# A change to a kernel

A Trainium2 kernel in raw Bass for eight cores. Each change is traced through the code before it is run; then its result is given, and at the end why.

## The inputs

From the reference program:

~~~python
kernel_name = 'mk_prb_d1_jaxref_1024_92bada'
def setup_inputs(seed: int = 0):
    np.random.seed(seed)
    _w = jnp.asarray
    def _L0_attn_setup():
        import jax, jax.numpy as jnp
        import numpy as np
        import math
        NEG_INF = -1e+38
        def wkv_scan(w, u, k, v):
            B, T, C = k.shape
            def step(carry, kv_t):
                a, b, pp = carry
                kt, vt = kv_t
                ww = u + kt
                q = jnp.maximum(pp, ww)
                e1 = jnp.exp(pp - q)
                e2 = jnp.exp(ww - q)
                y = (e1 * a + e2 * vt) / (e1 * b + e2)
                ww2 = pp + w
                q2 = jnp.maximum(ww2, kt)
                e1b = jnp.exp(ww2 - q2)
                e2b = jnp.exp(kt - q2)
                return ((e1b * a + e2b * vt, e1b * b + e2b, q2), y)
            init = (jnp.zeros((B, C), k.dtype), jnp.zeros((B, C), k.dtype), jnp.full((B, C), NEG_INF, k.dtype))
            kT = jnp.swapaxes(k, 0, 1)
            vT = jnp.swapaxes(v, 0, 1)
            _, ys = jax.lax.scan(step, init, (kT, vT))
            return jnp.swapaxes(ys, 0, 1)
        key = jax.random.key(seed)
        B, T, C = (16, 1024, 1024)
        k1, k2, k3, k4 = jax.random.split(key, 4)
        x = jax.random.normal(k1, (B, T, C), dtype=jnp.float32)
        scale = 0.02
        Wk = jax.random.normal(k2, (C, C), dtype=jnp.float32) * scale
        Wr = jax.random.normal(k3, (C, C), dtype=jnp.float32) * scale
        Wo = jax.random.normal(k4, (C, C), dtype=jnp.float32) * scale
        h = np.arange(C, dtype=np.float64)
        decay_speed = -5.0 + 8.0 * (h / (C - 1)) ** (0.7 + 1.3 * 1)
        zigzag = ((np.arange(C) + 1) % 3 - 1) * 0.5
        time_first = np.ones(C) * math.log(0.3) + zigzag
        return {'x': x, 'Wk': Wk, 'Wr': Wr, 'Wo': Wo, 'time_decay': jnp.asarray(decay_speed, dtype=jnp.float32), 'time_first': jnp.asarray(time_first, dtype=jnp.float32)}
    _L0_attn_in = _L0_attn_setup()
    def _L0_ffn_setup():
        import jax, jax.numpy as jnp
        import numpy as np
        DIM = 1024
        HIDDEN = 3072
        SCALE = 1.0 / 127.0
        def _dequant(w_int, dtype):
            return w_int.astype(dtype) * jnp.asarray(SCALE, dtype)
        key = jax.random.key(seed)
        k_x, k_g, k_u, k_d = jax.random.split(key, 4)
        x = jax.random.normal(k_x, (4, 2048, DIM), dtype=jnp.float32)
        w_gate = jax.random.randint(k_g, (HIDDEN, DIM), -127, 128, dtype=jnp.int32)
        w_up = jax.random.randint(k_u, (HIDDEN, DIM), -127, 128, dtype=jnp.int32)
        w_down = jax.random.randint(k_d, (DIM, HIDDEN), -127, 128, dtype=jnp.int32)
        return {'x': x, 'w_gate': w_gate, 'w_up': w_up, 'w_down': w_down}
    _L0_ffn_in = _L0_ffn_setup()
    _d = {
        "L0_attn_x": _L0_attn_in["x"],
        "L0_attn_Wk": _L0_attn_in["Wk"],
        "L0_attn_Wr": _L0_attn_in["Wr"],
        "L0_attn_Wo": _L0_attn_in["Wo"],
        "L0_attn_time_decay": _L0_attn_in["time_decay"],
        "L0_attn_time_first": _L0_attn_in["time_first"],
        "L0_ffn_w_gate": _L0_ffn_in["w_gate"],
        "L0_ffn_w_up": _L0_ffn_in["w_up"],
        "L0_ffn_w_down": _L0_ffn_in["w_down"],
    }
    _x0 = _d["L0_attn_x"]
    _d["L0_attn_x"] = jax.random.normal(jax.random.fold_in(jax.random.key(seed), 1), (8, 4096, 1024), dtype=_x0.dtype)
    del _x0
    return _d
~~~

## The kernel

This version passes the check below. Parts that the changes do not touch are left out, as marked.

~~~python
import numpy as np
import concourse.bass as bass
import concourse.mybir as mybir
from concourse.bass_utils import run_bass_kernel_spmd
from contextlib import ExitStack
F32 = mybir.dt.float32
BF16 = mybir.dt.bfloat16
F16 = mybir.dt.float16
I32 = mybir.dt.int32
Act = mybir.ActivationFunctionType
Alu = mybir.AluOpType
AX = mybir.AxisListType.X
NCORE = 8
T = 4096
C = 1024
HID = 3072
D = 128
TC = 512
NCH = T // TC
G = C // D
HG = HID // D
NT = TC // D
R = 4
NX = 4
# ... lines 25 to 45 stand in the diff
RING_END = []
for kind0, i0 in SLOTS:
# ... lines 48 to 62 stand in the diff
    gu_hbm = nc.dram_tensor("w_gu", [HG, D, 2048], I32, kind="ExternalInput").ap()
    kr_hbm = nc.dram_tensor("w_kr", [G, D, 2048], F32, kind="ExternalInput").ap()
    wd_hbm = nc.dram_tensor("w_dn", [D, 2, HG * 512], I32, kind="ExternalInput").ap()
    wo_hbm = nc.dram_tensor("w_o", [D, 2, G * 512], F32, kind="ExternalInput").ap()
# ... lines 67 to 81 stand in the diff
        names += [f"wd{i}" for i in range(8)] + ["wo0", "wo1", "xd0", "xd1"]
        for name in names:
            sem[name] = es.enter_context(nc.semaphore(name))
        def sb(name, shape, dt):
            return es.enter_context(nc.sbuf_tensor(name, shape, dt)).ap()
        tdt = sb("tdt", [D, G], F32)
        tft = sb("tft", [D, G], F32)
        etd = sb("etd", [D, G], F32)
        wv = sb("wv", [D, G], F32)
        ewv = sb("ewv", [D, G], F32)
        euv = sb("euv", [D, G], F32)
        eps_t = sb("eps_t", [D, 1], F32)
        nm = [sb(f"nm{i}", [D, G], F32) for i in range(2)]
        esb = sb("esb", [D, G], F32)
        kmax = sb("kmax", [D, G], F32)
        stt = sb("stt", [D, G, 2], F32)
        bnst = [sb(f"bnst{i}", [D, 12], F32) for i in range(2)]
        mv = [sb(f"mv{i}", [D, 2], F32) for i in range(2)]
        lnv = [sb(f"lnv{i}", [D, 1], F32) for i in range(2)]
        rstd = [sb(f"rstd{i}", [D, 1], F32) for i in range(2)]
        nbias = [sb(f"nbias{i}", [D, 1], F32) for i in range(2)]
        ones_t = sb("ones_t", [D, D], F16)
        ident = sb("ident", [D, D], F16)
        wd_bf = sb("wd_bf", [D, 2, HG * 512], BF16)
        wo_bf = sb("wo_bf", [D, 2, G * 512], BF16)
        ring = [sb(f"ring{i}", [D, 2048], BF16) for i in range(R)]
# ... lines 108 to 128 stand in the diff
            if NX <= l < 2 * NX:
                return sem[f"xa{l - NX}"], 16
            return sem[f"xl{l % NX}"], 16 * max(1, l // NX)
        def loaded(n):
            if n < NS:
# ... lines 134 to 140 stand in the diff
            c, j = i // 8, i % 8
            t0 = c * TC + (j % NT) * D
            return t0, (j // NT) * 512
        with nc.Block() as blk:
# ... lines 145 to 152 stand in the diff
                    t0, c0 = out_rows(i)
                    if i >= NXR:
                        sy.wait_ge(sem[f"st{i % NXR}"], 16 * (i // NXR))
                    sy.dma_start(out=xres[i % NXR],
                                 in_=x_hbm[t0:t0 + D, c0:c0 + 512]).then_inc(sem[f"xr{i % NXR}"], 16)
                def out_store(i):
                    t0, c0 = out_rows(i)
                    sy.wait_ge(sem["v_add"], i + 1)
                    sy.dma_start(out=out_hbm[t0:t0 + D, c0:c0 + 512],
                                 in_=xres[i % NXR]).then_inc(sem[f"st{i % NXR}"], 16)
                    if i + 3 < 8 * NCH:
                        res_load(i + 3)
                for l in range(2 * NX):
                    x_load(l)
                sy.dma_start(out=tdt, in_=td_hbm).then_inc(sem["io_td"], 16)
# ... lines 168 to 211 stand in the diff
            def _(gp):
                def wd_block(hg):
                    gp.dma_start(out=wd_bf[:, 0, hg * 512:(hg + 1) * 512],
                                 in_=wd_hbm[:, 0, hg * 512:(hg + 1) * 512]).then_inc(sem[f"wd{hg // 6}"], 16)
                def wo_block(k):
                    gp.dma_start(out=wo_bf[:, 0, k * 1024:(k + 1) * 1024],
                                 in_=wo_hbm[:, 0, k * 1024:(k + 1) * 1024]).then_inc(sem["wo0"], 16)
                def wd_second(k):
                    gp.dma_start(out=wd_bf[:, 1, k * 3072:(k + 1) * 3072],
                                 in_=wd_hbm[:, 1, k * 3072:(k + 1) * 3072]).then_inc(sem[f"wd{4 + k}"], 16)
                def wo_second():
                    gp.dma_start(out=wo_bf[:, 1, :], in_=wo_hbm[:, 1, :]).then_inc(sem["wo1"], 16)
                gp.wait_ge(sem["v_c"], 1)
                gp.affine_select(out=ident, in_=ones_t, pattern=[[1, D]], base=0, channel_multiplier=-1,
                                 compare_op=Alu.is_equal, fill=0.0).then_inc(sem["g_id"], 1)
                gp.wait_ge(sem["xl3"], 16)
                for n in range(NS):
                    if n >= R:
                        gp.wait_ge(*unit_done(n - R))
# ... lines 231 to 237 stand in the diff
                        wo_block(n - NS + 4)
                gp.wait_ge(sem["s_xt"], 2 * NX)
# ... lines 240 to 248 stand in the diff
                    pk, pi = SLOTS[q - 3]
                    if pk == "gu":
                        te.wait_ge(sem["v_h"], pi + 1)
                    elif pk == "kr":
                        te.wait_ge(sem["v_zA"], pi + 1)
                    else:
                        te.wait_ge(sem["s_ev"], pi + 1)
                        te.wait_ge(sem["v_ev"], pi + 1)
                def tr(l):
                    acquire("tr", l)
                    te.wait_ge(sem["s_xt"], l + 1)
                    for cb in range(G):
                        ins = te.matmul(bank("tr", l, cb // 4)[:, (cb % 4) * D:(cb % 4 + 1) * D],
                                        xt[l % 2][:, cb * D:(cb + 1) * D], ident, start=True, stop=True)
                    ins.then_inc(sem["t_tr"], 1)
                def xn_ready(c):
                    if c < 2:
# ... lines 266 to 277 stand in the diff
                                        start=(gc == 0), stop=(gc == G - 1))
                    ins.then_inc(sem[done_a], 1)
                    for gc in range(G):
# ... lines 281 to 296 stand in the diff
                        te.wait_ge(sem[f"wo{half}"], 16 if half else 64)
                    if j == 0:
                        te.wait_ge(sem["v_op"], G * (c + 1) if c else 2 * G - 1)
                    for g in range(G):
                        ins = te.matmul(ps_o[i % 2], outp[c % 2][:, g * TC + tt * D:g * TC + (tt + 1) * D],
                                        wo_bf[:, half, g * 512:(g + 1) * 512], start=False, stop=(g == G - 1))
                    ins.then_inc(sem["t_out"], 1)
                te.wait_ge(sem["g_id"], 1)
                for l in range(NT):
                    tr(l)
                xn_ready(0)
                proj("gu", 0, 0, "t_g", "t_u")
                tr(4)
                proj("gu", 1, 0, "t_g", "t_u")
                tr(5)
                proj("gu", 2, 0, "t_g", "t_u")
                tr(6)
                tr(7)
                proj("kr", 0, 0, "t_k", "t_r")
                xn_ready(1)
                for s in range(1, 2 * G):
                    for i in range(3 * s, 3 * s + 3):
# ... lines 319 to 327 stand in the diff
                        if 1 <= c < NCH - 1:
                            proj("kr", G * (c + 1) + g, c + 1, "t_k", "t_r")
                        out_unit(8 * c + g)
            @blk.scalar
            def _(sc):
                def ln_rstd(l):
                    sc.wait_ge(sem["v_bn"], l + 1)
                    sc.activation(out=lnv[l % 2], in_=mv[l % 2][:, 1:2], func=Act.Ln, bias=eps_t)
                    sc.drain()
# ... lines 337 to 342 stand in the diff
                        sc.wait_ge(sem["t_tr"], l - 1)
                    sc.wait_ge(sem["v_nb"], l + 1)
                    sc.activation(out=xt[l % 2], in_=x_tile(l), func=Act.Identity,
                                  bias=nbias[l % 2], scale=rstd[l % 2]).then_inc(sem["s_xt"], 1)
                def ln_flip(l):
# ... lines 348 to 356 stand in the diff
                    c, t = l // NT, l % NT
                    sc.wait_ge(sem["t_tr"], l + 1)
                    sc.copy(out=xn[c % 2][:, 0:4, t * D:(t + 1) * D],
                            in_=bank("tr", l, 0).rearrange("p (k t) -> p k t", t=D)).then_inc(sem["s_ev"], 1)
                def att_rec(a):
                    sc.wait_ge(sem["v_den"], a + 1)
                    sc.activation(out=den, in_=den, func=Act.Ln)
                    sc.drain()
# ... lines 365 to 370 stand in the diff
                    sc.activation(out=ek, in_=bank("kr", a, 0), func=Act.Exp, bias=nm[c % 2][:, g:g + 1])
                    sc.wait_ge(sem["t_r"], a + 1)
                    sc.activation(out=enr, in_=bank("kr", a, 1), func=Act.Exp,
                                  scale=-1.0).then_inc(sem["s_ek"], 1)
                def gate(i):
                    if i >= 3:
                        sc.wait_ge(sem["v_h"], i - 2)
# ... lines 378 to 383 stand in the diff
                ln_xt(0)
                ln_rstd(2)
                ln_xt(1)
                ln_ev(0)
                ln_rstd(3)
# ... lines 389 to 399 left out
                sc.wait_ge(sem["io_td"], 16)
                sc.activation(out=etd, in_=tdt, func=Act.Exp).then_inc(sem["s_etd"], 1)
                sc.wait_ge(sem["v_w"], 1)
                sc.activation(out=ewv, in_=wv, func=Act.Exp)
                sc.wait_ge(sem["io_tf"], 16)
                sc.activation(out=euv, in_=tft, func=Act.Exp).then_inc(sem["s_ew"], 1)
                gate(0)
                ln_ev(4)
                ln_xt(6)
                gate(1)
                ln_ev(5)
                ln_xt(7)
                gate(2)
                ln_ev(6)
                ln_ev(7)
                att_exp(0)
                for s in range(1, 2 * G):
                    for i in range(3 * s, 3 * s + 3):
                        gate(i)
                    att_rec(s - 1)
# ... lines 420 to 442 stand in the diff
                    ve.wait_ge(*x_landed(l))
                    for k in range(2):
                        ve.bn_stats(out=bnst[l % 2][:, 6 * k:6 * k + 6],
                                    in_=x_tile(l)[:, 512 * k:512 * (k + 1)])
                    ve.drain()
                    ve.bn_aggr(out=mv[l % 2], in_=bnst[l % 2]).then_inc(sem["v_bn"], 1)
                def ln_nb(l):
                    ve.wait_ge(sem["s_rstd"], l + 1)
                    if l >= 2:
                        ve.wait_ge(sem["s_xt"], l - 1)
                    ve.scalar_tensor_tensor(out=nbias[l % 2], in0=mv[l % 2][:, 0:1], scalar=-1.0,
                                            in1=rstd[l % 2], op0=Alu.mult, op1=Alu.mult).then_inc(sem["v_nb"], 1)
                def ln_ev(l):
                    c, t = l // NT, l % NT
                    ve.wait_ge(sem["t_tr"], l + 1)
                    ve.tensor_copy(xn[c % 2][:, 4:8, t * D:(t + 1) * D],
                                   bank("tr", l, 1).rearrange("p (k t) -> p k t", t=D)).then_inc(sem["v_ev"], 1)
                def att_max(a):
                    c, g = KR[a]
                    ve.wait_ge(sem["t_k"], a + 1)
                    ve.reduce_max(kmax[:, g:g + 1], bank("kr", a, 0), axis=AX)
                    ve.drain()
                    ve.scalar_tensor_tensor(out=nm[c % 2][:, g:g + 1], in0=kmax[:, g:g + 1], scalar=-1.0,
                                            in1=nm[(c + 1) % 2][:, g:g + 1],
                                            op0=Alu.mult, op1=Alu.min).then_inc(sem["v_nm"], 1)
                def att_scan(a):
                    g = KR[a][1]
                    ve.wait_ge(sem["s_es"], a + 1)
                    ve.drain()
                    ve.tensor_scalar_mul(SAB[:, :, 0], stt[:, g, :], esb[:, g:g + 1])
                    ve.wait_ge(sem["s_ek"], a + 1)
                    ve.tensor_mul(zA, ek, bank("kr", a, 1)).then_inc(sem["v_zA"], 1)
# ... lines 475 to 479 left out
                def att_den(a):
                    g = KR[a][1]
                    ve.drain()
                    ve.scalar_tensor_tensor(out=den, in0=ek, scalar=euv[:, g:g + 1], in1=SAB[:, 1, 0:TC],
                                            op0=Alu.mult, op1=Alu.add)
                    ve.scalar_tensor_tensor(out=zA, in0=zA, scalar=euv[:, g:g + 1], in1=SAB[:, 0, 0:TC],
                                            op0=Alu.mult, op1=Alu.add)
                    ve.tensor_copy(stt[:, g, :], SAB[:, :, TC])
                    ve.drain()
                    ve.scalar_tensor_tensor(out=den, in0=enr, scalar=1.0, in1=den,
                                            op0=Alu.add, op1=Alu.mult).then_inc(sem["v_den"], 1)
                def att_out(a):
                    c, g = KR[a]
                    ve.wait_ge(sem["s_rec"], a + 1)
                    ve.tensor_mul(outp[c % 2][:, g * TC:(g + 1) * TC], zA, den).then_inc(sem["v_op"], 1)
                def ffn_h(i):
                    c, hg = GU[i]
                    ve.wait_ge(sem["s_sil"], i + 1)
                    ve.wait_ge(sem["t_u"], i + 1)
# ... lines 499 to 504 stand in the diff
                    ve.tensor_add(xres[i % NXR], xres[i % NXR], ps_o[i % 2]).then_inc(sem["v_add"], 1)
                ve.memset(ones_t, 1.0)
                ve.memset(eps_t, EPS)
                ve.memset(nm[1], NM_INIT)
# ... lines 509 to 536 left out
                ffn_h(2)
# ... lines 538 to 540 left out
                for s in range(1, 2 * G):
                    att_scan(s - 1)
                    ffn_h(3 * s)
                    att_den(s - 1)
                    ffn_h(3 * s + 1)
                    ffn_h(3 * s + 2)
                    att_max(s)
                    att_out(s - 1)
                att_scan(2 * G - 1)
# ... lines 550 to 565 stand in the diff
                        if g >= 1:
# ... lines 567 to 578 stand in the diff
           L0_ffn_w_gate, L0_ffn_w_up, L0_ffn_w_down):
    x = np.asarray(L0_attn_x, dtype=np.float32)
    def cols(w, n):
        return np.asarray(w).reshape(n, D, G, D).transpose(0, 3, 2, 1)
# ... lines 583 to 586 left out
    w_gu = np.ascontiguousarray(np.stack([cols(L0_ffn_w_gate, HG), cols(L0_ffn_w_up, HG)], axis=2)
                                .reshape(HG, D, 2048).astype(np.int32))
    w_dn = np.ascontiguousarray(rows(L0_ffn_w_down, HG).astype(np.int32))
# ... lines 590 to 603 left out
~~~

## The check

Each version is built for the chip and then run in the instruction-level simulator with its race detector on. The run must end, and the outputs must be finite and agree with the reference within bounds. A version can fail by a data race, a semaphore race, a deadlock, NaN or inf, wrong values, a read of memory that it has not written, or a refusal by the build. The simulator fills memory that was never written with NaN and refuses most reads of bytes that still belong to an earlier tile.

## Change 1, to the kernel above

~~~diff
--- before.py
+++ after.py
@@ -25,21 +25,18 @@
 NXR = 4
 NM_INIT = 1.0e30
 EPS = 1e-5
+QP = HG // 2
+NPR = NCH // 2 - 1
+PPQ = 14
+CPQ = 6
 GU = [(0, 0), (0, 1), (0, 2), (1, 0), (1, 1), (1, 2)]
 for g0 in range(1, G):
     GU += [(0, 3 * g0), (1, 3 * g0), (0, 3 * g0 + 1), (1, 3 * g0 + 1), (0, 3 * g0 + 2), (1, 3 * g0 + 2)]
-GU += [(c0, h0) for c0 in range(2, NCH) for h0 in range(HG)]
 KR = [(s0 % 2, s0 // 2) for s0 in range(2 * G)] + [(c0, g0) for c0 in range(2, NCH) for g0 in range(G)]
 SLOTS = [("tr", l0) for l0 in range(NT)]
 SLOTS += [("gu", 0), ("tr", 4), ("gu", 1), ("tr", 5), ("gu", 2), ("tr", 6), ("tr", 7), ("kr", 0)]
 for s0 in range(1, 2 * G):
     SLOTS += [("gu", 3 * s0), ("gu", 3 * s0 + 1), ("gu", 3 * s0 + 2), ("kr", s0)]
-for c0 in range(NCH):
-    if c0 >= 2:
-        SLOTS += [("gu", HG * c0 + h0) for h0 in range(HG)]
-    for g0 in range(G):
-        if 1 <= c0 < NCH - 1:
-            SLOTS.append(("kr", G * (c0 + 1) + g0))
 SLOT_AT = {u: q for q, u in enumerate(SLOTS)}
 RING = []
 RING_AT = {}
@@ -48,15 +45,24 @@
     if kind0 == "tr":
         continue
     c0, row0 = GU[i0] if kind0 == "gu" else KR[i0]
-    use0 = 0 if c0 < 2 else c0 - 1
-    if (kind0, row0, use0) not in RING:
-        RING.append((kind0, row0, use0))
+    if (kind0, row0, 0) not in RING:
+        RING.append((kind0, row0, 0))
         RING_END.append(0)
-    n0 = RING.index((kind0, row0, use0))
+    n0 = RING.index((kind0, row0, 0))
     RING_AT[(kind0, i0)] = n0
     RING_END[n0] = i0 + 1
+NS = len(RING)
+for c0 in range(2, NCH):
+    for g0 in range(G):
+        RING_AT[("kr", G * c0 + g0)] = len(RING)
+        RING.append(("kr", g0, c0))
+        RING_END.append(G * c0 + g0 + 1)
+    if c0 % 2 == 0:
+        for h0 in range(HG):
+            RING_AT[("q", QP * (c0 // 2 - 1) + h0 // 2, h0 % 2)] = len(RING)
+            RING.append(("q", h0, c0))
+            RING_END.append(PPQ * (QP * (c0 // 2 - 1) + h0 // 2 + 1))
 NU = len(RING)
-NS = HG + G
 def build_nc():
     nc = bass.Bass("TRN2", target_bir_lowering=False)
     x_hbm = nc.dram_tensor("x_tm", [T, C], F32, kind="ExternalInput").ap()
@@ -67,15 +73,15 @@
     td_hbm = nc.dram_tensor("td_in", [D, G], F32, kind="ExternalInput").ap()
     tf_hbm = nc.dram_tensor("tf_in", [D, G], F32, kind="ExternalInput").ap()
     out_hbm = nc.dram_tensor("out_tm", [T, C], F32, kind="ExternalOutput").ap()
-    gu_bfd = nc.dram_tensor("gu_bfd", [HG, D, 2048], BF16, kind="Internal").ap()
+    gu_bfd = nc.dram_tensor("gu_bfd", [HG, D, 2048], F16, kind="Internal").ap()
     kr_bfd = nc.dram_tensor("kr_bfd", [G, D, 2048], BF16, kind="Internal").ap()
     es = ExitStack()
     with es:
         sem = {}
         names = ["io_td", "io_tf", "s_etd", "v_w", "s_ew", "g_id", "v_c",
-                 "t_tr", "t_g", "t_u", "t_k", "t_r", "t_out",
-                 "s_sil", "s_rstd", "s_xt", "s_ev", "s_es", "s_ek", "s_rec",
-                 "v_bn", "v_nb", "v_ev", "v_nm", "v_h", "v_zA", "v_den", "v_op", "v_add"]
+                 "t_tr", "t_g", "t_u", "t_k", "t_r", "t_out", "t_p", "g_t", "g_s",
+                 "s_sil", "s_rstd", "s_xt", "s_ev", "s_es", "s_ek", "s_rec", "s_cp", "s_sq",
+                 "v_bn", "v_nb", "v_ev", "v_nm", "v_h", "v_zA", "v_den", "v_op", "v_add", "v_cc", "v_hq"]
         names += [f"ldc{i}" for i in range(R)] + [f"ldb{i}" for i in range(R)] + [f"wb{i}" for i in range(R)]
         names += [f"xl{i}" for i in range(NX)] + [f"xa{i}" for i in range(NX)]
         names += [f"xr{i}" for i in range(NXR)] + [f"st{i}" for i in range(NXR)]
@@ -108,21 +114,37 @@
         h_act = [sb(f"h_act{i}", [D, HG * TC], BF16) for i in range(2)]
         outp = [sb(f"outp{i}", [D, G * TC], BF16) for i in range(2)]
         xn = [sb(f"xn{i}", [D, G, TC], F16) for i in range(2)]
-        x_buf = [sb(f"x_buf{i}", [D, C], F32) for i in range(NX)]
-        xt = [sb(f"xt{i}", [D, C], F16) for i in range(2)]
+        x_all = sb("x_all", [D, NX * C], F32)
+        work = sb("work", [D, 5640], F32)
         xres = [sb(f"xres{i}", [D, 512], F32) for i in range(NXR)]
-        silu = [sb(f"silu{i}", [D, TC], F32) for i in range(3)]
-        ek = sb("ek", [D, TC], F32)
-        enr = sb("enr", [D, TC], F32)
-        zA = sb("zA", [D, TC], F32)
-        den = sb("den", [D, TC], F32)
-        SAB = sb("SAB", [D, 2, TC + 4], F32)
+        x_buf = [x_all[:, i * C:(i + 1) * C] for i in range(NX)]
+        x_sum = x_all.bitcast(F16).rearrange("p (k b t) -> p k b t", k=4, b=G // 2)
+        ek, enr, zA, den = [work[:, 512 * i:512 * (i + 1)] for i in range(4)]
+        SAB = work[:, 2048:2048 + 2 * (TC + 4)].rearrange("p (a t) -> p a t", a=2)
+        silu = [work[:, 3080 + 512 * i:3080 + 512 * (i + 1)] for i in range(3)]
+        xt = [work[:, 4616 + 512 * i:4616 + 512 * (i + 1)].bitcast(F16) for i in range(2)]
+        c1b = [work[:, 512 * i:512 * (i + 1)] for i in range(2)]
+        u2b = [work[:, 1024 + 512 * i:1024 + 512 * (i + 1)] for i in range(2)]
+        u3b = [work[:, 2048 + 512 * i:2048 + 512 * (i + 1)] for i in range(2)]
+        sil21 = work[:, 3072:3584]
+        w_sum = [work[:, 3584 + 512 * i:4096 + 512 * i].bitcast(F16).rearrange("p (m j) -> p m j", m=2)
+                 for i in range(4)]
         pair = [[es.enter_context(nc.psum_tensor(f"ps{i}_{m}", [D, 512], F32)).ap() for m in range(2)]
                 for i in range(3)]
         ps_o = [es.enter_context(nc.psum_tensor(f"ps_o{i}", [D, 512], F32)).ap() for i in range(2)]
         x_first = wd_bf[:, 1, 0:2 * NX * C].bitcast(F32)
         def bank(kind, idx, m):
+            if kind == "kr" and idx >= 2 * G:
+                return pair[2 - idx % 2][m]
             return pair[SLOT_AT[(kind, idx)] % 3][m]
+        def bank_x(qd, m):
+            return pair[2 - qd % 2][m]
+        bank_v = pair[0]
+        bank_w = ps_o
+        def row_w(n):
+            return ring[n % R] if RING[n][0] == "kr" else ring[n % R].bitcast(F16)
+        def row_parts(n):
+            return row_w(n).rearrange("p (m k j) -> p m k j", m=2, k=2)
         def x_tile(l):
             return x_first[:, (l - NX) * C:(l - NX + 1) * C] if NX <= l < 2 * NX else x_buf[l % NX]
         def x_landed(l):
@@ -134,7 +156,10 @@
                 return sem[f"ldc{n % R}"], 16 * (n // R + 1)
             return sem[f"ldb{n % R}"], 16 * ((n - NS) // R + 1)
         def unit_done(n):
-            return sem["t_u" if RING[n][0] == "gu" else "t_r"], RING_END[n]
+            return sem[{"gu": "t_u", "kr": "t_r", "q": "t_p"}[RING[n][0]]], RING_END[n]
+        def flips_landed(eng, c):
+            for i in range(2):
+                eng.wait_ge(sem[f"xd{i}"], 32 * (c - 1))
         def wb_done(n):
             return sem[f"wb{n % R}"], 16 * (n // R + 1)
         def out_rows(i):
@@ -145,8 +170,11 @@
             @blk.sync
             def _(sy):
                 def x_load(l):
+                    c = l // NT
                     if l >= 2 * NX:
                         sy.wait_ge(sem["s_xt"], l - NX + 1 if l >= 3 * NX else l - 2 * NX + 1)
+                    if c >= 4 and c % 2 == 0 and l % NT == 0:
+                        sy.wait_ge(sem["t_p"], PPQ * QP * (c // 2 - 1))
                     sy.dma_start(out=x_tile(l),
                                  in_=x_hbm[l * D:(l + 1) * D, :]).then_inc(x_landed(l)[0], 16)
                 def res_load(i):
@@ -168,44 +196,46 @@
                 sy.dma_start(out=tft, in_=tf_hbm).then_inc(sem["io_tf"], 16)
                 for i in range(3):
                     res_load(i)
-                for n in range(NU + R):
-                    if n < NU:
-                        kind, row, use = RING[n]
-                        scr = gu_bfd if kind == "gu" else kr_bfd
-                        if use == 0:
-                            sy.wait_ge(*loaded(n))
-                            sy.dma_start(out=scr[row], in_=ring[n % R]).then_inc(sem[f"wb{n % R}"], 16)
-                            if 12 <= n < 12 + 2 * NX and n % 2 == 0:
-                                x_load(2 * NX + n // 2 - 6)
-                        else:
-                            sy.wait_ge(*unit_done(n - R))
-                            if n - R < NS:
-                                sy.wait_ge(*wb_done(n - R))
-                            if use == 1:
-                                sy.wait_ge(*wb_done(RING.index((kind, row, 0))))
-                            sy.dma_start(out=ring[n % R], in_=scr[row]).then_inc(sem[f"ldb{n % R}"], 16)
-                    m = n - R
-                    if m == NS - 1:
-                        for i in range(7):
-                            out_store(i)
-                    if m < NS:
-                        continue
-                    kind, row, use = RING[m]
-                    c = use + 1
-                    if kind == "kr":
-                        if row >= 1 or c == 2:
-                            out_store(8 * (c - 1) + row - 1)
-                        if c == 2 and row == 0:
-                            x_load(NT * (c + 1))
-                        if c + 1 < NCH and row in (0, 2, 4):
-                            x_load(NT * (c + 1) + row // 2 + 1)
-                    else:
-                        if row == 1:
-                            out_store(8 * (c - 1) + 7)
-                        if row == 20 and c + 2 < NCH:
-                            x_load(NT * (c + 2))
-                for i in range(8 * (NCH - 1), 8 * NCH):
-                    out_store(i)
+                def row_load(n):
+                    kind, row, c = RING[n]
+                    sy.wait_ge(*unit_done(n - R))
+                    sy.dma_start(out=row_w(n), in_=(kr_bfd if kind == "kr" else gu_bfd)[row]
+                                 ).then_inc(sem[f"ldb{n % R}"], 16)
+                for n in range(NS):
+                    kind, row, c = RING[n]
+                    sy.wait_ge(*loaded(n))
+                    sy.dma_start(out=(gu_bfd if kind == "gu" else kr_bfd)[row],
+                                 in_=row_w(n)).then_inc(sem[f"wb{n % R}"], 16)
+                    if 12 <= n < 12 + 2 * NX and n % 2 == 0:
+                        x_load(2 * NX + n // 2 - 6)
+                for i in range(R):
+                    sy.wait_ge(sem[f"wb{i}"], 16 * (NS // R))
+                n = NS
+                while n < NS + R:
+                    row_load(n)
+                    n += 1
+                for c in range(NCH):
+                    if c >= 2 and c % 2 == 0:
+                        out_store(8 * c - 1)
+                        for qd in range(QP):
+                            for r in range(2):
+                                row_load(n)
+                                n += 1
+                    for g in range(G):
+                        if 1 <= c and n < NU:
+                            row_load(n)
+                            n += 1
+                        if g >= 1:
+                            out_store(8 * c + g - 1)
+                        elif c % 2 == 1:
+                            out_store(8 * c - 1)
+                        if c + 2 < NCH and c % 2 == 0:
+                            if c >= 2 and g == 0:
+                                for t in range(NT):
+                                    x_load(NT * (c + 2) + t)
+                            if 2 <= g < 2 + NT:
+                                x_load(NT * (c + 3) + g - 2)
+                out_store(8 * NCH - 1)
                 for i in range(NXR):
                     sy.wait_ge(sem[f"st{i}"], 16 * len(range(i, 8 * NCH, NXR)))
             @blk.gpsimd
@@ -231,7 +261,7 @@
                         gp.wait_ge(*wb_done(n - R))
                     kind, row, use = RING[n]
                     src = gu_hbm if kind == "gu" else kr_hbm
-                    gp.dma_start(out=ring[n % R], in_=src[row]).then_inc(sem[f"ldc{n % R}"], 16)
+                    gp.dma_start(out=row_w(n), in_=src[row]).then_inc(sem[f"ldc{n % R}"], 16)
                     if 4 <= n < 4 + HG:
                         wd_block(n - 4)
                     if n >= NS - 4:
@@ -240,9 +270,56 @@
                 for k in range(4):
                     wd_second(k)
                 wo_second()
+                def w_sums(qd):
+                    na, nb = RING_AT[("q", qd, 0)], RING_AT[("q", qd, 1)]
+                    a, b = row_parts(na), row_parts(nb)
+                    s1, s2, s4 = w_sum[0], w_sum[1], w_sum[2 + qd % 2]
+                    gp.wait_ge(*loaded(nb))
+                    if qd >= 1:
+                        gp.wait_ge(sem["t_p"], PPQ * (qd - 1) + 6)
+                    gp.tensor_tensor(out=s1, in0=b[:, :, 0, :], in1=b[:, :, 1, :],
+                                     op=Alu.add).then_inc(sem["g_s"], 1)
+                    gp.wait_ge(*loaded(na))
+                    gp.wait_ge(sem["g_s"], 4 * qd + 1)
+                    gp.tensor_tensor(out=s2, in0=s1, in1=a[:, :, 0, :],
+                                     op=Alu.subtract).then_inc(sem["g_s"], 1)
+                    gp.tensor_tensor(out=b[:, :, 0, :], in0=a[:, :, 0, :], in1=b[:, :, 0, :],
+                                     op=Alu.subtract).then_inc(sem["g_s"], 1)
+                    gp.wait_ge(sem["g_s"], 4 * qd + 2)
+                    gp.tensor_tensor(out=s4, in0=a[:, :, 1, :], in1=s2,
+                                     op=Alu.subtract).then_inc(sem["g_s"], 1)
+                for p in range(NPR):
+                    c = 2 * p + 2
+                    lo, hi = slice(0, G // 2), slice(G // 2, G)
+                    gp.wait_ge(sem["s_xt"], NT * (c + 2))
+                    flips_landed(gp, c)
+                    flips_landed(gp, c + 1)
+                    if p == 0:
+                        gp.wait_ge(sem["v_h"], 2 * HG)
+                    gp.tensor_tensor(out=x_sum[:, 0], in0=xn[1][:, lo, :], in1=xn[0][:, lo, :],
+                                     op=Alu.subtract).then_inc(sem["g_t"], 1)
+                    gp.wait_ge(sem["g_t"], 4 * p + 1)
+                    gp.tensor_tensor(out=x_sum[:, 1], in0=xn[1][:, hi, :], in1=x_sum[:, 0],
+                                     op=Alu.subtract).then_inc(sem["g_t"], 1)
+                    w_sums(QP * p)
+                    gp.tensor_tensor(out=x_sum[:, 2], in0=xn[1][:, hi, :], in1=xn[1][:, lo, :],
+                                     op=Alu.subtract).then_inc(sem["g_t"], 1)
+                    gp.wait_ge(sem["g_t"], 4 * p + 2)
+                    gp.tensor_tensor(out=x_sum[:, 3], in0=xn[0][:, hi, :], in1=x_sum[:, 1],
+                                     op=Alu.subtract).then_inc(sem["g_t"], 1)
+                    for qd in range(QP * p + 1, QP * (p + 1)):
+                        w_sums(qd)
             @blk.tensor
             def _(te):
                 def acquire(kind, idx):
+                    if kind == "kr" and idx >= 2 * G:
+                        if idx == 2 * G:
+                            te.wait_ge(sem["v_h"], 2 * HG)
+                        c, g = KR[idx]
+                        if c >= 3 and c % 2 == 1 and g < 2:
+                            te.wait_ge(sem["v_hq"], 4 * QP * (c // 2) - (0 if g else 4))
+                        te.wait_ge(sem["v_zA"], idx - 1)
+                        return
                     q = SLOT_AT[(kind, idx)]
                     if q < 3:
                         return
@@ -266,12 +343,11 @@
                         te.wait_ge(sem["s_ev"], NT * (c + 1))
                         te.wait_ge(sem["v_ev"], NT * (c + 1))
                     else:
-                        for i in range(2):
-                            te.wait_ge(sem[f"xd{i}"], 32 * (c - 1))
+                        flips_landed(te, c)
                 def proj(kind, idx, c, done_a, done_b):
                     acquire(kind, idx)
                     n = RING_AT[(kind, idx)]
-                    w = ring[n % R]
+                    w = row_w(n)
                     te.wait_ge(*loaded(n))
                     for gc in range(G):
                         ins = te.matmul(bank(kind, idx, 0), w[:, gc * D:(gc + 1) * D], xn[c % 2][:, gc, :],
@@ -281,16 +357,88 @@
                         ins = te.matmul(bank(kind, idx, 1), w[:, C + gc * D:C + (gc + 1) * D], xn[c % 2][:, gc, :],
                                         start=(gc == 0), stop=(gc == G - 1))
                     ins.then_inc(sem[done_b], 1)
+                def product(out, w, x, start, stop):
+                    for k in range(G // 2):
+                        ins = te.matmul(out, w[:, k * D:(k + 1) * D], x[:, k, :],
+                                        start=(start and k == 0), stop=(stop and k == G // 2 - 1),
+                                        skip_group_check=True)
+                    ins.then_inc(sem["t_p"], 1)
+                def quad(p, k):
+                    qd = QP * p + k
+                    c = 2 * p + 2
+                    na, nb = RING_AT[("q", qd, 0)], RING_AT[("q", qd, 1)]
+                    a, b = row_parts(na), row_parts(nb)
+                    b11, b21, b22 = xn[0][:, 0:G // 2, :], xn[0][:, G // 2:G, :], xn[1][:, G // 2:G, :]
+                    t1, t2, t3, t4 = [x_sum[:, i] for i in range(4)]
+                    s1, s2, s4 = w_sum[0], w_sum[1], w_sum[2 + qd % 2]
+                    xg, xu = bank_x(qd, 0), bank_x(qd, 1)
+                    if k == 0:
+                        flips_landed(te, c + 1)
+                        te.wait_ge(sem["v_zA"], G * (c + 1))
+                    te.wait_ge(*loaded(na))
+                    if qd >= 2:
+                        te.wait_ge(sem["s_sq"], 4 * (qd - 2) + 3)
+                    product(xg, a[:, 0, 0, :], b11, True, False)
+                    if qd >= 2:
+                        te.wait_ge(sem["v_hq"], 4 * (qd - 2) + 3)
+                    product(xu, a[:, 1, 0, :], b11, True, False)
+                    if k == 0:
+                        te.wait_ge(sem["g_t"], 4 * p + 1)
+                    te.wait_ge(sem["g_s"], 4 * qd + 1)
+                    if qd >= 1:
+                        te.wait_ge(sem["v_cc"], CPQ * (qd - 1) + 4)
+                    product(bank_v[0], s1[:, 0, :], t1, True, False)
+                    if k == 0:
+                        te.wait_ge(sem["g_t"], 4 * p + 2)
+                    te.wait_ge(sem["g_s"], 4 * qd + 2)
+                    te.wait_ge(sem["s_cp"], CPQ * qd + 1)
+                    product(xg, s2[:, 0, :], t2, False, False)
+                    te.wait_ge(sem["s_cp"], CPQ * qd + 2)
+                    product(xu, s2[:, 1, :], t2, False, False)
+                    if qd >= 1:
+                        te.wait_ge(sem["v_cc"], CPQ * qd)
+                    product(bank_v[1], s1[:, 1, :], t1, True, False)
+                    if k == 0:
+                        te.wait_ge(sem["g_t"], 4 * p + 3)
+                    te.wait_ge(sem["g_s"], 4 * qd + 3)
+                    te.wait_ge(sem["s_cp"], CPQ * qd + 3)
+                    product(xg, b[:, 0, 0, :], t3, False, False)
+                    te.wait_ge(sem["s_cp"], CPQ * qd + 4)
+                    product(xu, b[:, 1, 0, :], t3, False, False)
+                    if k == 0:
+                        te.wait_ge(sem["v_add"], 8 * c)
+                    product(bank_w[0], a[:, 0, 1, :], b21, True, True)
+                    if k == 0:
+                        te.wait_ge(sem["g_t"], 4 * p + 4)
+                    te.wait_ge(sem["s_cp"], CPQ * qd + 5)
+                    product(xg, b[:, 0, 1, :], t4, False, True)
+                    te.wait_ge(sem["g_s"], 4 * qd + 4)
+                    te.wait_ge(sem["v_cc"], CPQ * qd + 1)
+                    product(bank_v[0], s4[:, 0, :], b22, False, True)
+                    product(bank_w[1], a[:, 1, 1, :], b21, True, True)
+                    te.wait_ge(sem["s_cp"], CPQ * qd + 6)
+                    product(xu, b[:, 1, 1, :], t4, False, True)
+                    te.wait_ge(sem["v_cc"], CPQ * qd + 3)
+                    product(bank_v[1], s4[:, 1, :], b22, False, True)
+                def h_ready(c, left):
+                    if c < 2:
+                        te.wait_ge(sem["v_h"], 2 * HG - left)
+                    else:
+                        te.wait_ge(sem["v_hq"], 4 * QP * (c // 2) - 4 * left)
                 def out_unit(i):
                     c, j = i // 8, i % 8
                     half, tt = j // NT, j % NT
                     if i >= 2:
                         te.wait_ge(sem["v_add"], i - 1)
+                    if c >= 2 and c % 2 == 0 and j < 2:
+                        te.wait_ge(sem["v_cc"], CPQ * QP * (c // 2))
                     for hg in range(HG):
                         if c == 0 and tt == 0 and hg % 6 == 0:
                             te.wait_ge(sem[f"wd{4 * half + hg // 6}"], 16 if half else 96)
-                        if j == 0 and hg in (0, HG - 1):
-                            te.wait_ge(sem["v_h"], HG * max(c + 1, 2) - (1 if hg == 0 else 0))
+                        if j == 0 and hg == 0:
+                            h_ready(c, 1)
+                        if j == 0 and hg == HG - 2:
+                            h_ready(c, 0)
                         te.matmul(ps_o[i % 2], h_act[c % 2][:, hg * TC + tt * D:hg * TC + (tt + 1) * D],
                                   wd_bf[:, half, hg * 512:(hg + 1) * 512], start=(hg == 0), stop=False)
                     if c == 0 and tt == 0:
@@ -319,9 +467,9 @@
                         proj("gu", i, GU[i][0], "t_g", "t_u")
                     proj("kr", s, KR[s][0], "t_k", "t_r")
                 for c in range(NCH):
-                    if c >= 2:
-                        for hg in range(HG):
-                            proj("gu", HG * c + hg, c, "t_g", "t_u")
+                    if c >= 2 and c % 2 == 0:
+                        for k in range(QP):
+                            quad(c // 2 - 1, k)
                     if 1 <= c < NCH - 1:
                         xn_ready(c + 1)
                     for g in range(G):
@@ -337,6 +485,9 @@
                     sc.activation(out=rstd[l % 2], in_=lnv[l % 2], func=Act.Exp,
                                   scale=-0.5).then_inc(sem["s_rstd"], 1)
                 def ln_xt(l):
+                    c = l // NT
+                    if c >= 4 and c % 2 == 0 and l % NT == 0:
+                        sc.wait_ge(sem["t_p"], PPQ * QP * (c // 2 - 1))
                     if l >= 2 * NT + 2:
                         sc.wait_ge(sem[f"xd{l % 2}"], 16 * (l // 2 - NT))
                     elif l >= 2:
@@ -348,9 +499,12 @@
                     c, t = l // NT, l % NT
                     sc.wait_ge(sem["s_xt"], l + 1)
                     if t == 0:
-                        sc.wait_ge(sem["t_u"], HG * (c - 1) if c > 2 else 2 * HG)
-                        if c == 2:
-                            sc.wait_ge(sem["t_r"], 2 * G - 1)
+                        if c < 4:
+                            sc.wait_ge(sem["t_u"], 2 * HG)
+                            sc.wait_ge(sem["t_r"], 2 * G - 1 if c == 2 else 2 * G)
+                        else:
+                            sc.wait_ge(sem["t_p"], PPQ * QP * (c // 2 - 1))
+                            sc.wait_ge(sem["t_r"], G * (c - 1))
                     sc.dma_start(out=xn[c % 2][:, :, t * D:(t + 1) * D], in_=xt[l % 2],
                                  transpose=True).then_inc(sem[f"xd{l % 2}"], 16)
                 def ln_ev(l):
@@ -365,6 +519,8 @@
                     sc.activation(out=den, in_=den, func=Act.Exp, scale=-1.0).then_inc(sem["s_rec"], 1)
                 def att_exp(a):
                     c, g = KR[a]
+                    if c >= 3 and c % 2 == 1 and g == 0:
+                        sc.wait_ge(sem["v_hq"], 4 * QP * (c // 2))
                     sc.wait_ge(sem["v_nm"], a + 1)
                     sc.activation(out=esb[:, g:g + 1], in_=nm[(c + 1) % 2][:, g:g + 1], func=Act.Exp,
                                   bias=nm[c % 2][:, g:g + 1], scale=-1.0).then_inc(sem["s_es"], 1)
@@ -378,6 +534,31 @@
                     sc.wait_ge(sem["t_g"], i + 1)
                     sc.activation(out=silu[i % 3], in_=bank("gu", i, 0), func=Act.Silu,
                                   scale=1.0 / 127.0).then_inc(sem["s_sil"], 1)
+                def quad(qd):
+                    def copied(buf, src, prod):
+                        sc.wait_ge(sem["t_p"], PPQ * qd + prod)
+                        sc.copy(out=buf, in_=src).then_inc(sem["s_cp"], 1)
+                    def silu_of(out, src):
+                        sc.activation(out=out, in_=src, func=Act.Silu,
+                                      scale=1.0 / 127.0).then_inc(sem["s_sq"], 1)
+                    if qd >= 1:
+                        sc.wait_ge(sem["v_hq"], 4 * (qd - 1) + 2)
+                    copied(c1b[0], bank_x(qd, 0), 1)
+                    copied(c1b[1], bank_x(qd, 1), 2)
+                    if qd >= 1:
+                        sc.wait_ge(sem["v_hq"], 4 * qd)
+                    copied(u2b[0], bank_x(qd, 0), 4)
+                    copied(u2b[1], bank_x(qd, 1), 5)
+                    copied(u3b[0], bank_x(qd, 0), 7)
+                    copied(u3b[1], bank_x(qd, 1), 8)
+                    sc.wait_ge(sem["v_cc"], CPQ * qd + 1)
+                    silu_of(u3b[0], u3b[0])
+                    sc.wait_ge(sem["v_cc"], CPQ * qd + 2)
+                    silu_of(c1b[0], c1b[0])
+                    sc.wait_ge(sem["t_p"], PPQ * qd + 10)
+                    silu_of(sil21, bank_x(qd, 0))
+                    sc.wait_ge(sem["v_cc"], CPQ * qd + 4)
+                    silu_of(u2b[0], u2b[0])
                 sc.wait_ge(sem["v_c"], 1)
                 ln_rstd(0)
                 ln_rstd(1)
@@ -420,23 +601,26 @@
                     att_exp(s)
                 att_rec(2 * G - 1)
                 for c in range(NCH):
-                    if c >= 2:
-                        att_rec(G * (c + 1) - 1)
-                        for hg in range(HG):
-                            gate(HG * c + hg)
+                    if c >= 2 and c % 2 == 0:
+                        for k in range(QP):
+                            quad(QP * (c // 2 - 1) + k)
+                    late = 1 - c % 2
                     for g in range(G):
                         a = G * (c + 1) + g
-                        l = NT * (c + 2) + g // 2
+                        l = NT * (c + 2) + g - late
+                        here = c + 2 < NCH and 0 <= g - late < NT
                         if 1 <= c < NCH - 1 and g >= 1:
                             att_rec(a - 1)
-                        if c + 2 < NCH and g % 2 == 0:
+                        if here:
                             ln_rstd(l)
+                        if c + 2 < NCH and 1 <= g - late <= NT:
+                            ln_flip(l - 1)
                         if 1 <= c < NCH - 1:
                             att_exp(a)
-                        if c + 2 < NCH and g % 2 == 0:
+                        if here:
                             ln_xt(l)
-                        if c + 2 < NCH and g % 2 == 1:
-                            ln_flip(l)
+                    if 1 <= c < NCH - 1:
+                        att_rec(G * (c + 2) - 1)
             @blk.vector
             def _(ve):
                 def ln_bn(l):
@@ -499,6 +683,39 @@
                     ve.scalar_tensor_tensor(out=h_act[c % 2][:, hg * TC:(hg + 1) * TC], in0=bank("gu", i, 1),
                                             scalar=1.0 / (127.0 * 127.0), in1=silu[i % 3],
                                             op0=Alu.mult, op1=Alu.mult).then_inc(sem["v_h"], 1)
+                def quad(qd):
+                    k = qd % QP
+                    def h_tile(row, ch):
+                        return h_act[ch][:, (2 * k + row) * TC:(2 * k + row + 1) * TC]
+                    def summed(buf, src):
+                        ve.tensor_add(buf, buf, src).then_inc(sem["v_cc"], 1)
+                    def h_out(row, ch, up, sil):
+                        ve.scalar_tensor_tensor(out=h_tile(row, ch), in0=up, scalar=1.0 / (127.0 * 127.0),
+                                                in1=sil, op0=Alu.mult, op1=Alu.mult).then_inc(sem["v_hq"], 1)
+                    ve.wait_ge(sem["s_cp"], CPQ * qd + 5)
+                    summed(u3b[0], bank_v[0])
+                    ve.wait_ge(sem["t_p"], PPQ * qd + 9)
+                    summed(c1b[0], bank_w[0])
+                    ve.wait_ge(sem["s_cp"], CPQ * qd + 6)
+                    summed(u3b[1], bank_v[1])
+                    ve.wait_ge(sem["t_p"], PPQ * qd + 11)
+                    summed(u2b[0], bank_v[0])
+                    ve.wait_ge(sem["s_sq"], 4 * qd + 1)
+                    ve.wait_ge(sem["v_cc"], CPQ * qd + 3)
+                    h_out(1, 1, u3b[1], u3b[0])
+                    ve.wait_ge(sem["t_p"], PPQ * qd + 12)
+                    summed(c1b[1], bank_w[1])
+                    ve.wait_ge(sem["s_sq"], 4 * qd + 2)
+                    ve.wait_ge(sem["v_cc"], CPQ * qd + 5)
+                    h_out(0, 0, c1b[1], c1b[0])
+                    ve.wait_ge(sem["s_sq"], 4 * qd + 3)
+                    ve.wait_ge(sem["t_p"], PPQ * qd + 13)
+                    h_out(1, 0, bank_x(qd, 1), sil21)
+                    ve.wait_ge(sem["t_p"], PPQ * qd + 14)
+                    summed(u2b[1], bank_v[1])
+                    ve.wait_ge(sem["s_sq"], 4 * qd + 4)
+                    ve.wait_ge(sem["v_cc"], CPQ * qd + 6)
+                    h_out(0, 1, u2b[1], u2b[0])
                 def res_add(i):
                     ve.wait_ge(sem[f"xr{i % NXR}"], 16 * (i // NXR + 1))
                     ve.wait_ge(sem["t_out"], i + 1)
@@ -550,16 +767,15 @@
                 att_den(2 * G - 1)
                 att_out(2 * G - 1)
                 for c in range(NCH):
-                    if c >= 1:
-                        res_add(8 * c - 1)
-                    if c >= 2:
-                        att_out(G * (c + 1) - 1)
-                        for hg in range(HG):
-                            ffn_h(HG * c + hg)
+                    if c >= 2 and c % 2 == 0:
+                        for k in range(QP):
+                            quad(QP * (c // 2 - 1) + k)
+                    late = 1 - c % 2
                     for g in range(G):
                         a = G * (c + 1) + g
-                        l = NT * (c + 2) + g // 2
-                        if c + 2 < NCH and g % 2 == 0:
+                        l = NT * (c + 2) + g - late
+                        here = c + 2 < NCH and 0 <= g - late < NT
+                        if here:
                             ln_bn(l)
                         if 1 <= c < NCH - 1:
                             att_max(a)
@@ -567,12 +783,14 @@
                             res_add(8 * c + g - 1)
                         if 1 <= c < NCH - 1 and g >= 1:
                             att_out(a - 1)
-                        if c + 2 < NCH and g % 2 == 0:
+                        if here:
                             ln_nb(l)
                         if 1 <= c < NCH - 1:
                             att_scan(a)
                             att_den(a)
-                res_add(8 * NCH - 1)
+                    if 1 <= c < NCH - 1:
+                        att_out(G * (c + 2) - 1)
+                    res_add(8 * c + 7)
     return nc
 def kernel(L0_attn_x, L0_attn_Wk, L0_attn_Wr, L0_attn_Wo,
            L0_attn_time_decay, L0_attn_time_first,
~~~

### Trace

1. Hunks in order.
- Constants: `QP=12`, `NPR=3`, `PPQ=14`, `CPQ=6`. GU and SLOTS keep only the first two chunks.
- RING: 32 first-use rows, then per chunk 8 kr rows, plus 24 "q" rows for even chunks.
- `gu_bfd` becomes F16. New semaphores are t_p, g_t, g_s, s_cp, s_sq, v_cc, v_hq.
- SBUF: x_buf and x_sum share `x_all`. ek, enr, zA, den, SAB, silu and xt share `work` with c1b, u2b, u3b, sil21 and w_sum.
- PSUM: kr from index 16 and the quads use pair[2] and pair[1]; bank_v = pair[0]; bank_w = ps_o.
- Sync: new row, x and store order. GpSimd: operand sums. Tensor: 14 products per quad. Scalar: copies and Silu. Vector: sums and h. The LN and attention tails move.

2. Algebra. With A11=a k0, A12=a k1, A21=b k0, A22=b k1, the sums are s1=A21+A22, s2=s1−A11, s4=A12−s2, and b k0 becomes A11−A21. On the x side t1=B12−B11, t2=B22−t1, t3=B22−B12, t4=B21−t2.
- xg holds P1, then U2=P1+s2t2, then U3, then U3+A22·t4=C21.
- bank_v[0] holds P5, then P5+P3. So u3+P5=C22, u2+P5+P3=C12, and c1+bank_w=C11.
- `h_out(1,1)`, `(0,0)`, `(1,0)`, `(0,1)` take these in the right places. Weight sums stay within 508, exact in F16. The values are right.

3. PSUM in quad 0. Products in order: 1 xg, 2 xu, 3 v0, 4 xg, 5 xu, 6 v1, 7 xg, 8 xu, 9 w0, 10 xg, 11 v0, 12 w1, 13 xu, 14 v1.
- The copy of xg after product 1 gives s_cp 1, which product 4 awaits. Product 7 awaits 3, product 10 awaits 5, product 13 awaits 6. Product 11 awaits v_cc 1 and product 14 awaits v_cc 3.
- Each `start=True` owns its bank, so the written bits of a group survive between its products.
- Quad 0 takes pair[2], last used by kr 22; `te.wait_ge(sem["v_zA"], G * (c + 1))` = 24 frees it. Bank_w on the first quad awaits v_add 16. No bank conflict is found.

4. Ring positions. kr for chunk 2 is 32..39, q is 40..63, kr for chunk 3 is 64..71, kr for chunk 4 is 72..79. Sync loads 32..35, then eight more in c=1, reaching 43, so rows 40..43 (quads 0 and 1) are requested before `out_store(15)`. In c=2 it loads 44..67, then 68..75. Row 44 awaits unit 40, whose end is t_p 14, met by quad 0. Row 72 awaits kr of chunk 3, row 4, issued at te c=2, g=4. No cycle appears.

5. x_all. F16 holds 8192 elements = 4·4·512. GpSimd awaits `s_xt` NT·(c+2)=16 before x_sum[0]. The load of tile 16 awaits t_p 168, all 12 quads. Closed both ways.

6. Upper part of work. w_sum covers 3584..5632 words, silu 3080..4616, xt 4616..5640. Writing s4 over xt needs landed flips: chunk 3 requires xd ≥ 64 each, and two flips per parity per chunk give 64. silu is covered by v_h 48. The next write of xt awaits t_p 168. w_sum reuse awaits `PPQ*(qd-1)+6`, after s1 and s2 were consumed; s4 alternates. The cross-core Pool hazard does not arise, since these are same-partition operations, and g_s waits stand between them anyway.

7. Lower part of work: who last used those bytes when scalar's quad(0) writes them?
- c1b[0] = 0..512 = ek, c1b[1] = enr, u2b[0] = 1024..1536 = zA, u2b[1] = 1536..2048 = den, u3b lies over SAB.
- Scalar ends c=1 with `att_rec(G * (c + 2) - 1)` = att_rec(23), which awaits v_den 24. That orders att_den(23)'s reads of ek, enr and SAB before c1b and u3b.
- zA and den have a later reader: vector's `att_out(G * (c + 2) - 1)`, which awaits s_rec 24 and runs `ve.tensor_mul(outp..., zA, den)` with v_op to 24. It can only start after scalar's att_rec(23).

8. Does anything make scalar's `copied(u2b[0], bank_x(qd, 0), 4)` follow that multiply?
- Scalar's own waits at qd=0: `if qd >= 1` skips both v_hq waits, leaving t_p 1, 2, 4, 5. No v_op wait.
- Tensor up to product 5: flips, v_zA 24 (incremented in att_scan(23), before att_out), loaded(40), g_t, g_s, s_cp 1 and 2. The wait for v_add 16 stands before product 9, too late. The v_op 24 wait sits in out_unit(16), after all quads. The last out_unit before the quad, 15, awaits v_add 14, that is res_add(13); even res_add(14) precedes att_out(23) in vector order.
- GpSimd: s_xt 16, flips, v_h 48, loaded(41), loaded(40). By step 4 those loads are issued in sync's c=1 loop, behind out_store values no later than v_add 15 and before out_store(15), whose v_add 16 would have implied v_op 24.
- So no semaphore from att_out(23) or any later vector instruction reaches scalar before u2b[0] or u2b[1] is written. The engines are independent and ordered only by semaphores, as the Trainium skill's architecture overview states.
The read of zA and den and the writes of u2b are unordered.

9. Does a later pair repair itself? At p=1, qd=12, scalar awaits v_hq 46 and 48, both reached in pair 0, long before att_out(39). The same gap returns, and again at p=2. In the opposite direction att_exp awaits `v_hq` 4·QP·(c//2), so reuse of quad buffers by attention is covered; only the entry into the quads is open.

10. Timing. Product 4 comes about a dozen matmuls after v_zA 24, while the multiply needs one vector pass after s_rec, so the values would probably survive. A race detector working on ordering still sees write against read.

11. Remaining places. h_act[1] is written by h_out after t_p waits that follow out_unit(15) on tensor, so its readers are finished. Flips into xn[0] for chunk 4 await t_p 168 and t_r 24. Scalar, vector and Pool operands are legal: Pool touches only SBUF, and each vector sum has one PSUM input. All ring write-backs are awaited before reloading.

12. Weighing. The arithmetic, banks, ring and progress hold. The one fault is scalar's copies into u2b[0] and u2b[1], over zA and den, with no wait on v_op for att_out(23). It exists on every schedule as a missing order and comes at the first quad, even if values come out right. The forecast is a data race reported in SBUF between the vector multiply and the scalar copy.

Verdict before the run: it fails with a data race (chance of passing: 12 in 100).

### Result

The version failed with a data race.

~~~text
RaceCondition: Single-core race (core 0)
WRITE(work) without proper synchronization with prior op READ(work) which is DVE instruction #404, but this WRITE is only synchronized with DVE instructions through #403.
Prior Instruction I-10715 : DVE TensorTensor out=[dt.bfloat16@outp0_set+3584:[[4096, 128], [1, 512]]] in=[dt.float32@work_set+1024:[[5640, 128], [1, 512]], dt.float32@work_set+1536:[[5640, 128], [1, 512]]] op=AluOpType.mult  update:S[v_op]++1
Current Instruction I-8594 : ACT TensorCopy out=[dt.float32@work_set+1024:[[5640, 128], [1, 512]]] in=[dt.float32@ps2_0_set:[[512, 128], [1, 512]]]  update:S[s_cp]++1
~~~

## Trying a fix

Step 8 names this fault. DVE #404, the tensor_mul of att_out(23), reads work at 1024 and 1536; scalar's copy into u2b[0] at 1024 is ordered only through #403. Step 9's later pairs need it too: v_op at G * (c + 1), before both u2b copies.

~~~diff
--- before.py
+++ after.py
@@ -548,4 +548,6 @@
                     if qd >= 1:
                         sc.wait_ge(sem["v_hq"], 4 * qd)
+                    if qd % QP == 0:
+                        sc.wait_ge(sem["v_op"], G * (2 * (qd // QP) + 3))
                     copied(u2b[0], bank_x(qd, 0), 4)
                     copied(u2b[1], bank_x(qd, 1), 5)
~~~

At qd 0, 12 and 24 the wait asks v_op for 24, 40 and 56, the counts after att_out(23), att_out(39) and att_out(55). Each multiply needs only s_rec from scalar's preceding att_rec and earlier vector work, so no cycle arises. It also covers u2b[1]. ek, enr and SAB are already covered by v_den. The remaining risk is a second race among the many shared buffers or ring rows; a recount of the banks, flips and operand sums shows none. Chance of passing: 86 in 100.

The patched version passed the check.

The run confirms that the v_op wait closes the reported race and that no second fault shows in the simulator; the patched version was not run on a chip. The patch cures the fault. The wait stands once per pair of chunks, after the two `c1b` copies, so those may still overlap the multiply, and the shared `work` layout and the quads stay. The run does not test the waits for the second and third pairs separately.

## Why change 1 failed

The rule is that engines are ordered only by semaphores, from the Trainium skill's architecture overview. Before the change, `zA` and `den` were tensors of their own, and scalar had no `u2b` to copy over them. On a chip the two accesses are unordered too. However, scalar first runs two 512-column copies, so the multiply has likely finished reading (not run).

The trace in hindsight. The forecast was right, by the real cause. Step 8 decided it: it followed scalar's, tensor's and GpSimd's waits and found none that carries v_op 24 before the `u2b` writes. Step 7 found the late reader, and step 9 showed that the later pairs need the same wait.

The first result settles the pair on `zA` and `u2b[0]`. The patched version adds only the v_op wait, so its pass supports the closures on PSUM, ring rows, x_all and progress in the simulator, not on a chip. The timing in step 10 was an estimate that no run shows.

To carry over. When separate buffers are folded into one shared region, list the last reads and writes of each old buffer on every engine, and check that the first new writer is ordered after each of them. The reader's own semaphore does this, and so, for a compute reader, does the count of a later compute instruction of the same engine, directly or through a chain of waits; a count raised before the reader does not. Check the first trip separately where waits are skipped by `if qd >= 1`, and each later entry where the old buffers have been used again in between.
